# A change to a kernel

A Trainium2 kernel in Tile. Each change is traced through the code before it is run; then its result is given, and at the end why.

## The inputs

From the reference program:

~~~python
kernel_name = 'mk_gps_d1_gnn_r16_5ec06f'
~~~

The reference program's inputs, by name, type and shape:

~~~text
x: float32 [625, 768]
src: int32 [20625]
dst: int32 [20625]
edge_weight1: float32 [20625, 1]
L0_gnn_W_ah: float32 [768, 768]
L0_gnn_b_ah: float32 [768]
L0_gnn_W0: float32 [768, 768]
L0_gnn_a_src0: float32 [4, 192]
L0_gnn_a_dst0: float32 [4, 192]
L0_gnn_b0: float32 [768]
L0_gnn_W1: float32 [768, 768]
L0_gnn_a_src1: float32 [4, 192]
L0_gnn_a_dst1: float32 [4, 192]
L0_gnn_b1: float32 [768]
L0_gnn_W2: float32 [768, 768]
L0_gnn_a_src2: float32 [4, 192]
L0_gnn_a_dst2: float32 [4, 192]
L0_gnn_b2: float32 [768]
L0_gnn_W_out: float32 [2304, 768]
L0_gnn_b_out: float32 [768]
L0_mix_w_qkv: float32 [768, 2304]
L0_mix_w_proj: float32 [768, 768]
L0_mix_b_proj: float32 [768]
L0_ffn_W1_w: float32 [768, 2304]
L0_ffn_W1_b: float32 [2304]
L0_ffn_W2_w: float32 [768, 768]
L0_ffn_W2_b: float32 [768]
L0_ffn_r_w: float32 [768, 8]
L0_ffn_r_b: float32 [8]
L0_ffn_fc_w: float32 [8, 768, 3072]
L0_ffn_fc_b: float32 [8, 3072]
L0_ffn_proj_w: float32 [8, 3072, 768]
L0_ffn_proj_b: float32 [8, 768]
L0_ffn_ln1_w: float32 [768]
L0_ffn_ln1_b: float32 [768]
L0_ffn_ln2_w: float32 [768]
L0_ffn_ln2_b: float32 [768]
~~~

## The kernel

This version passes the check below. Parts that the changes do not touch are left out, as marked.

~~~python
from contextlib import ExitStack
import concourse.bass as bass
import concourse.tile as tile
from concourse import mybir
from concourse.masks import make_identity
from concourse._compat import with_exitstack
F32 = mybir.dt.float32
F16 = mybir.dt.float16
BF16 = mybir.dt.bfloat16
I32 = mybir.dt.int32
U32 = mybir.dt.uint32
AF = mybir.ActivationFunctionType
OP = mybir.AluOpType
AX = mybir.AxisListType
PSUM = bass.MemoryType.PSUM
DRAM = bass.MemoryType.DRAM
N = 625
D = 768
P = 128
TP = 125
NT = N // TP
NC = D // P
HALF = D // 2
NL = 3
GH = 4
GC = D // GH
NEXP = 8
FF = 4 * D
NF = FF // P
NH2 = 313
BANK = 512
EDGES = 20625
NEG = -1e30
@with_exitstack
def kernel_body(ctx: ExitStack, tc: tile.TileContext, a: dict, out: bass.AP):
    nc = tc.nc
    const = ctx.enter_context(tc.tile_pool(name="const", bufs=1))
    xpool = ctx.enter_context(tc.tile_pool(name="xpool", bufs=1))
    fms = ExitStack()
    small = ctx.enter_context(tc.tile_pool(name="small", bufs=4))
    dram = ctx.enter_context(tc.tile_pool(name="dram", bufs=1, space=DRAM))
    fm = fms.enter_context(tc.tile_pool(name="fm", bufs=1))
    wpool = fms.enter_context(tc.tile_pool(name="wpool", bufs=3))
# ... lines 44 to 56 left out
    def move_rows(engine, dst, src):
        engine.dma_start(dst[0:112], src[0:112])
        engine.dma_start(dst[112:TP], src[112:TP])
    def bcast_row(pool, vec, name):
        n = vec.shape[-1]
        t = pool.tile([P, n], F32, tag=name, name=name)
        nc.gpsimd.dma_start(t, vec.partition_broadcast(P))
        return t
# ... lines 65 to 70 left out
        ve = small.tile([TP, 1], F32, tag="ve", name=f"ve_{name}")
        nc.vector.tensor_scalar_add(ve, mv[:, 1:2], 1e-5)
        rs = small.tile([TP, 1], F32, tag="rs", name=f"rs_{name}")
        nc.gpsimd.tensor_tensor(rs, ve, mhalf[0:TP, 0:1], OP.pow)
        return mv, rs
    ident = const.tile([P, P], F32, name="ident")
    make_identity(nc, ident)
    mhalf = const.tile([P, NC], F32, name="mhalf")
    nc.vector.memset(mhalf, -0.5)
    esb = ExitStack()
    adj = esb.enter_context(tc.tile_pool(name="adj", bufs=1))
    AT = adj.tile([TP, NT, N], F32, name="AT")
    pse_ = ExitStack()
    psb = pse_.enter_context(tc.tile_pool(name="psb", bufs=4, space=PSUM))
    psm = pse_.enter_context(tc.tile_pool(name="psm", bufs=2, space=PSUM))
    def b1(name):
        return psb.tile([P, BANK], F32, tag="b1", name=name)
    def mm(name):
        return psm.tile([P, 2 * BANK], F32, tag="mm", name=name)
    def blocks(ps):
        return ps[:, 0:NT * P].rearrange("p (t n) -> p t n", t=NT)[:, :, 0:TP]
    es = ExitStack()
    apool = es.enter_context(tc.tile_pool(name="apool", bufs=1, reuse_waits="tile"))
    maskb = apool.tile([TP, NT, N], BF16, name="maskb")
    ohp = es.enter_context(tc.tile_pool(name="ohp", bufs=6, reuse_waits="tile"))
    mxp = es.enter_context(tc.tile_pool(name="mxp", bufs=1, reuse_waits="tile"))
    tc.mark_branch_hint_location("far", "LikelyTaken", engines=[
        mybir.EngineType.PE, mybir.EngineType.DVE, mybir.EngineType.Activation, mybir.EngineType.Pool, mybir.EngineType.SP])
    NJ = EDGES // TP
    NJ3 = NJ // 3
    SPREAD = 20
    idx_i = []
    loads = ExitStack()
    loads.enter_context(tc.manual_schedule(engines={mybir.EngineType.SP, mybir.EngineType.Activation}))
    for s, (name, eng) in enumerate((("src", nc.scalar), ("dst", nc.sync))):
        idx_i.append(mxp.tile([TP, N], I32, tag="row", name=f"{name}_i", bufs=3)[0:NJ3, 0:3 * TP])
        eng.dma_start(idx_i[s], a[name].rearrange("(q e) -> q e", q=NJ3))
    xs = xpool.tile([TP, NT, D], F32, name="xs")
    def load_x(t):
        move_rows(nc.scalar if t == 1 else nc.sync, xs[:, t, :], a["x"][t * TP:(t + 1) * TP, :])
# ... lines 111 to 118 left out
    brow0 = apool.tile([NC, P], F32, name="brow0")
    nc.scalar.dma_start(brow0, a["L0_gnn_b_ah"].rearrange("(c p) -> c p", p=P))
    loads.close()
    brow = apool.tile([60 - NC, P], F32, name="brow")
    def load_brow():
        r0 = 0
        for nm in ("L0_gnn_b0", "L0_gnn_b1", "L0_gnn_b2", "L0_ffn_W1_b", "L0_ffn_W2_b",
                   "L0_ffn_ln1_w", "L0_ffn_ln1_b", "L0_ffn_ln2_w", "L0_ffn_ln2_b"):
            v = a[nm] if nm != "L0_ffn_W1_b" else a[nm][2 * D:3 * D]
            nc.sync.dma_start(brow[r0:r0 + NC, :], v.rearrange("(c p) -> c p", p=P))
            r0 += NC
    iota = apool.tile([TP, N + 1], F16, name="iota")
    nc.gpsimd.iota(iota, pattern=[[1, N + 1]], base=0, channel_multiplier=0,
                   allow_small_or_imprecise_dtypes=True)
    far = apool.tile([TP, NJ], F32, name="far")
    nc.gpsimd.iota(far, pattern=[[1, NJ]], base=0, channel_multiplier=0,
                   allow_small_or_imprecise_dtypes=True)
    odd = mxp.tile([TP, N], F32, tag="qk", name="odd", bufs=3)[0:NJ3, 0:3 * TP]
    nc.gpsimd.iota(odd.rearrange("q (r e) -> q r e", r=3), pattern=[[2, 3], [0, TP]], base=1, channel_multiplier=6,
                   allow_small_or_imprecise_dtypes=True)
    A = apool.tile([TP, NT, N], F32, name="A")
    ones_col = const.tile([P, 1], F32, name="ones_col")
    nc.vector.memset(ones_col, 1.0)
    fetch = const.tile([P, 1], F32, name="fetch")
    nc.scalar.copy(fetch, ones_col)
    for b in range(NT):
        (nc.vector if b < 3 else nc.gpsimd).memset(A[:, b, :], 0.0)
# ... lines 146 to 156 stand in the diff
        xn = ohp.tile([P, D], F32, tag="xn", name=f"xn{t}", bufs=XB)[0:TP]
        nc.vector.tensor_scalar(xn, xs[:, t, :], mv[:, 0:1], rs, op0=OP.subtract, op1=OP.mult)
        return xn
    front = ExitStack()
    front.enter_context(tc.manual_schedule(engines={mybir.EngineType.PE, mybir.EngineType.Pool}))
    with tc.manual_schedule(engines={mybir.EngineType.DVE}):
        rf = [mxp.tile([P, N], F32, tag="kk", name=f"rf{s}", bufs=2)[0:NJ3, 0:3 * TP] for s in range(2)]
        nc.vector.scalar_tensor_tensor(odd, odd, -0.5 * PER, idx_i[1], op0=OP.mult, op1=OP.add)
        nc.vector.scalar_tensor_tensor(odd, odd, -1.0, odd, op0=OP.mult, op1=OP.max)
        far_s = small.tile([NJ3, 1], F32, tag="fs", name="far_s")
        nc.vector.tensor_reduce(far_s, odd, AX.X, OP.max)
        nc.vector.tensor_scalar(far_s, far_s, float(SPREAD), None, op0=OP.is_gt)
        ps = b1("psfar")
        nc.tensor.matmul(ps[0:1, 0:1], far_s, ones_col[0:NJ3], start=True, stop=True)
        missed = apool.tile([1, 1], I32, name="missed")
# ... lines 172 to 174 left out
        ps = []
        for s in range(2):
            ps.append(b1(f"ps_{s}"))
            for r in range(3):
                nc.tensor.transpose(ps[s][0:TP, r * NJ3:(r + 1) * NJ3], rf[s][:, r * TP:(r + 1) * TP], ident[0:NJ3, 0:NJ3])
        st = [row_stats(xs[:, t, :], f"x{t}") for t in range(2)]
        xn = [norm_rows(0, st[0])]
        for s, f in enumerate((src_f, dst_f)):
            nc.vector.tensor_copy(f.rearrange("p (q r) -> p r q", r=3), ps[s][0:TP, 0:NJ].rearrange("p (r q) -> p r q", r=3))
        xn.append(norm_rows(1, st[1]))
        nc.vector.scalar_tensor_tensor(far, far, -PER, dst_f, op0=OP.mult, op1=OP.add)
        nc.vector.tensor_scalar(far, far, -0.5 * PER, None, op0=OP.add)
        nc.vector.scalar_tensor_tensor(far, far, -1.0, far, op0=OP.mult, op1=OP.max)
        nc.vector.tensor_scalar(far, far, float(SPREAD), None, op0=OP.is_gt)
        src_b = apool.tile([TP, NJ], F32, name="src_b")
        nc.vector.tensor_scalar(src_b, src_f, -1.0, -0.5, op0=OP.mult, op1=OP.add)
        dst_all = apool.tile([TP, NJ], F32, name="dst_all")
        nc.vector.tensor_copy(dst_all, dst_f)
        nc.vector.scalar_tensor_tensor(dst_f, far, -2.0 * N, dst_f, op0=OP.mult, op1=OP.add)
        xn.append(norm_rows(2))
    ST = N + 1
    def by_signs(j):
        return j > 5 and j % 3 > 0
    def sources(j):
        os_ = ohp.tile([TP, ST], F16, tag="os", name=f"os{j}")
        if by_signs(j):
            nc.scalar.activation(os_, iota, AF.Sign, bias=src_b[:, j:j + 1])
# ... lines 202 to 217 stand in the diff
        nc.vector.tensor_add(far, far, dst_all)
        with tc.For_i(0, NJ, 1) as i:
            os_ = ohp.tile([TP, ST], F16, tag="os", name="os_far")[:, 0:N]
            nc.vector.tensor_scalar(os_, iota[:, 0:N], src_f[:, bass.ds(i, 1)], None, op0=OP.is_equal)
            od_ = ohp.tile([TP, ST], F16, tag="os", name="od_far")[:, 0:N]
            nc.vector.tensor_scalar(od_, iota[:, 0:N], far[:, bass.ds(i, 1)], None, op0=OP.is_equal)
            for b in range(NT):
                ps = mm(f"far{b}")
                for lo, hi in ((0, BANK), (BANK, N)):
                    nc.tensor.matmul(ps[0:TP, lo:hi], od_[:, b * TP:(b + 1) * TP], os_[:, lo:hi], start=True, stop=True)
                nc.vector.tensor_add(A[:, b, :], A[:, b, :], ps[0:TP, 0:N])
    ab = {}
    def load_vectors(l):
        for s, nm in enumerate(("a_src", "a_dst")):
            ab[l, s] = apool.tile([P, D], F32, tag=f"ab{s}", name=f"ab{l}{s}", bufs=1)
            nc.gpsimd.dma_start(ab[l, s], a[f"L0_gnn_{nm}{l}"].rearrange("h c -> (h c)").partition_broadcast(P))
    bcol = const.tile([P, 60], F32, name="bcol")
    B_AH, B_G, B_V, B_W2, LN1W, LN1B, LN2W, LN2B = 0, 6, 24, 30, 36, 42, 48, 54
    b_proj = bcast_row(apool, a["L0_mix_b_proj"], "b_proj")
    AHEAD = 7
# ... lines 238 to 264 stand in the diff
            pt = b1(f"ptx{t}_{c0}").rearrange("p (c n) -> p c n", c=4)
            for c in range(c0, c1):
                nc.tensor.transpose(pt[:, c - c0, 0:TP], xn[:, c * P:(c + 1) * P], ident[0:TP, 0:TP])
            nc.scalar.copy(xnT[:, c0:c1, t * TP:(t + 1) * TP], pt[:, 0:c1 - c0, 0:TP])
    wa = const.tile([P, NC, 2 * NL * GH], F32, name="wa")
    wal = {}
    def load_fold(n):
        if n >= NL * NC:
            return
        l, k = divmod(n, NC)
        if k == 0:
            load_vectors(l)
        wal[n] = ohp.tile([P, D], F32, tag="wal", name=f"wal{n}", bufs=3)
        nc.sync.dma_start(wal[n], a[f"L0_gnn_W{l}"][k * P:(k + 1) * P, :])
    def fold_vectors(n):
        load_fold(n + 2)
        l, k = divmod(n, NC)
        for s in range(2):
            for h in range(GH):
                jk = ohp.tile([P, GC], F32, tag="jk", name=f"jk{n}{s}{h}", bufs=2)
                col = s * NL * GH + l * GH + h
                nc.vector.tensor_tensor_reduce(
                    jk, wal[n][:, h * GC:(h + 1) * GC], ab[l, s][:, h * GC:(h + 1) * GC],
                    1.0, 0.0, OP.mult, OP.add, wa[:, k, col:col + 1])
    HV = ((0, NH2), (NH2, N))
    def half_product(name, w, c0, hv, halves=HV):
        ps = b1(name)
        lo, hi = halves[hv]
        for k in range(NC):
            nc.tensor.matmul(ps[:, 0:hi - lo], w[:, k, c0:c0 + P], xnT[:, k, lo:hi],
                             start=(k == 0), stop=(k == NC - 1))
        return ps[:, 0:hi - lo]
    x1T = big("x1T", 1)
    def x1_slice(c, hv):
        g, cc = divmod(c, 3)
        halves = ((0, 2 * TP), (2 * TP, N))
        ps = half_product(f"psx1_{c}{hv}", wah[g], cc * P, hv, halves)
# ... lines 302 to 310 left out
    tq4 = (home[:, 9:11], apool.tile([P, 1, NH2], F32, name="tq4"))
# ... lines 312 to 315 left out
    def load_pair(n):
# ... lines 317 to 319 left out
        w4 = wt[:, 0:2 * D].rearrange("p (r k c) -> p r k c", r=2, k=NC)
        for r, (s, c) in enumerate(pair_chunks(n)):
            nc.sync.dma_start(w4[:, r], wq[:, :, s, c * P:(c + 1) * P])
        more = wt[:, 2 * D:3 * D].rearrange("p (i k c) -> p i k c", i=2, k=3)
        A = {(r, h): w4[:, r, 3 * h:3 * h + 3, :] for r in range(2) for h in range(2)}
        mix[n] = dict(A=A, S={1: A[1, 0], 2: more[:, 0], 3: more[:, 1]})
    def pair_sum(n, i):
        if n >= len(PAIRS):
            return
        A, S = mix[n]["A"], mix[n]["S"]
        if i == 0:
            nc.vector.tensor_add(S[3], A[0, 0], A[1, 0])
        elif i == 1:
            nc.vector.tensor_add(S[1], A[1, 0], A[1, 1])
        elif i == 2:
            nc.vector.tensor_add(S[2], S[1], A[0, 0])
        else:
            t = ohp.tile([P, D], F32, tag="xn", name=f"s4p5_{n}", bufs=XB)
            S[4] = t[:, 0:HALF].rearrange("p (k c) -> p k c", k=3)
            mix[n]["p5"] = t[:, HALF:HALF + NH2]
            nc.vector.tensor_add(S[4], S[2], A[0, 1])
    def pair_step(n, i, j):
        q = mix[n]
        A, S = q["A"], q["S"]
        if i == 0:
            load_pair(n + 2)
            t = ohp.tile([P, D], F32, tag="xn", name=f"p1u_{n}", bufs=XB)
            q["p1"], q["u"] = t[:, 0:NH2], t[:, HALF:HALF + NH2]
            q["X"], q["Y"] = (b1(f"{nm}_q{n}")[:, 0:NH2] for nm in ("X", "Y"))
            if n % 3 < 2:
                q["to"] = [mxp.tile([P, N], F32, tag="qk", name=f"qk{n}_{s}", bufs=3) for s in range(2)]
            else:
                q["to"] = [yT[:, c, :] for s, c in pair_chunks(n)]
        if i == 3:
            q["Z"] = b1(f"Z_q{n}")[:, 0:NH2]
        to = q["to"]
        bank, st, mv, dst, first = (
            ("X", A[0, 0], xq[0, 0], q["p1"], True), ("Y", S[3], tq[3], to[1][:, NH2:N], True),
            ("X", S[2], tq[2], q["u"], False), ("Z", A[0, 1], xq[1, 0], to[0][:, 0:NH2], True),
            ("X", S[1], tq[1], q["p5"], False), ("Y", A[1, 1], None, to[1][:, 0:NH2], False),
            ("X", S[4], xq[1, 1], to[0][:, NH2:N], False))[i]
        ps = q[bank]
        for k in range(3):
            m = mv[:, k, :] if mv is not None else tq4[k // 2][:, k % 2, :]
            nc.tensor.matmul(ps, st[:, k, :], m, start=(first and k == 0), stop=(k == 2), skip_group_check=True)
        nc.scalar.copy(dst, ps[:, NH2 - (dst.shape[-1]):NH2])
# ... lines 366 to 368 left out
        if i == 3:
            later(j + AHEAD, lambda: nc.vector.tensor_add(to[0][:, 0:NH2], to[0][:, 0:NH2], q["p1"]))
        if i == 4:
            later(j + AHEAD, lambda: nc.vector.tensor_sub(to[1][:, NH2:N], to[1][:, NH2:N], q["p5"][:, 1:NH2]))
        if i == 5:
            later(j + AHEAD, lambda: nc.vector.tensor_sub(to[1][:, 0:NH2], to[1][:, 0:NH2], q["u"]))
        if i < 6:
            return
        if n % 3 == 2:
            for r, (s, c) in enumerate(pair_chunks(n)):
                later(j + AHEAD + r, lambda r=r, c=c: nc.vector.tensor_mul(to[r], to[r], mix["kk", c]))
            return
        c = pair_chunks(n)[0][1]
        sx = small.tile([P, 2, 2], F32, tag="sx", name=f"sx{c}")
        rn = small.tile([P, 2], F32, tag="rn", name=f"rn{c}")
        sn = small.tile([P, 2], F32, tag="sn", name=f"sn{c}")
        di = small.tile([P, 1], F32, tag="di", name=f"di{c}")
        cq = small.tile([P, 1], F32, tag="cq", name=f"cq{c}")
        def sums():
            for s in range(2):
                for m, f in ((1, AF.Copy), (0, AF.Square)):
                    jq = mxp.tile([P, N], BF16, tag="jq", name=f"jq{c}_{s}{m}", bufs=1)
                    nc.scalar.activation(jq, to[s], f, accum_out=sx[:, m, s:s + 1])
        def norms():
            kk = mix["kk", c] = mxp.tile([P, N], F32, tag="kk", name=f"kk{c}", bufs=2)
            nc.gpsimd.tensor_tensor(rn, sx[:, 0, :], mhalf[:, 0:2], OP.pow)
            nc.scalar.activation(kk, to[1], AF.Square, scale=rn[:, 1:2])
        def factor():
            kk = mix["kk", c]
            nc.vector.tensor_mul(sn, sx[:, 1, :], rn)
            nc.vector.tensor_scalar(di, sn[:, 0:1], sn[:, 1:2], float(N), op0=OP.mult, op1=OP.add)
            nc.vector.reciprocal(di, di)
            nc.vector.tensor_mul(cq, rn[:, 0:1], di)
            nc.vector.scalar_tensor_tensor(kk, to[0], cq, kk, op0=OP.mult, op1=OP.mult)
        later(j + AHEAD, sums)
        later(j + AHEAD + 3, norms)
        later(j + AHEAD + 6, factor)
# ... lines 406 to 410 left out
    asT = apool.tile([2 * NH, N], F32, name="asT")
    def terms(hv):
        lo, hi = HV[hv]
        ps = b1(f"psas{hv}")
        for k in range(NC):
            nc.tensor.matmul(ps[0:2 * NH, 0:hi - lo], wa[:, k, :], x1T[:, k, lo:hi], start=(k == 0), stop=(k == NC - 1))
        nc.scalar.copy(asT[:, lo:hi], ps[0:2 * NH, 0:hi - lo])
    def node_terms():
        nc.gpsimd.dma_start(row_d, asT)
        ps = b1("psad")
        for t in range(NT):
            nc.tensor.transpose(ps[0:TP, t * 2 * NH:(t + 1) * 2 * NH], asT[:, t * TP:(t + 1) * TP],
                                ident[0:2 * NH, 0:2 * NH])
        nc.scalar.copy(asd.rearrange("p t h -> p (t h)"), ps[0:TP, 0:NT * 2 * NH])
        nc.scalar.mul(as02, asd[:, :, 0:NH], 0.2)
    def head_row(p, half):
        row = mxp.tile([TP, N], F32, tag="row", name=f"row{p}_{half}", bufs=3)
        nc.gpsimd.dma_start(row, row_d[p].partition_broadcast(TP))
        return row
    def head_max(p, row, blks):
        for i in blks:
            jk = mxp.tile([TP, N], BF16, tag="jm", name=f"jm{p}_{i}", bufs=1)
            nc.vector.tensor_tensor_reduce(jk, row, maskb[:, i, :], 1.0, -3e38, OP.add, OP.max, mx[:, i, p:p + 1])
    work = [(2, lambda j, c=c, hv=hv: x1_slice(c, hv)) for hv in range(2) for c in range(NC)]
    work += [(len(steps), lambda j, n=n, steps=steps: [pair_step(n, i, j) for i in steps])
             for n in range(len(PAIRS)) for steps in ((0, 1), (2, 3), (4, 5, 6))]
    total = sum(w for w, fn in work)
    work = iter(work)
    def row_sums(i):
        if i == 0:
            nc.vector.tensor_sub(tq[1], xq[0, 0], xq[0, 1])
        elif i == 1:
            nc.vector.scalar_tensor_tensor(tq[2], tq[1], -1.0, xq[1, 1], op0=OP.mult, op1=OP.subtract)
# ... lines 444 to 454 left out
    def tile_work(j):
# ... lines 456 to 464 left out
            piece(j)
            n_done += size
        if j == 3:
            load_pair(0)
        if j in (14, 18, 22, 26):
            row_sums((j - 14) // 4)
        if j in (28, 29, 30, 31):
            pair_sum(0, j - 28)
        if j == 33:
            load_pair(1)
        if j in sums_at:
            pair_sum(*sums_at.pop(j))
        if 10 <= j < 10 + 4 * NL * NC and j % 4 == 2:
            fold_vectors((j - 10) // 4)
        if j in (84, 87):
            terms((j - 84) // 3)
        if j == 90:
            node_terms()
        if 92 <= j < 92 + 4 * NT and j % 4 == 0:
            t = (j - 92) // 4
            nc.vector.tensor_add(xs[:, t, :], xs[:, t, :], b_proj[0:TP])
        if j >= 97 and (j - 97) % 4 == 0 and p0 < NH:
            head_max(p0, rowt.pop(p0), range(2))
            p0 += 1
        if j >= 91 and len(rowt) < 3 and p0 + len(rowt) < NH:
            p = p0 + len(rowt)
            rowt[p] = head_row(p, 0)
    with tc.manual_schedule(engines={mybir.EngineType.DVE}):
        pb = b1("pb0")
        nc.tensor.transpose(pb[:, 0:NC], brow0, ident[0:NC, 0:NC])
        nc.scalar.copy(bcol[:, 0:NC], pb[:, 0:NC])
        for t in range(2):
            first_rows(t, xn[t])
        load_ah(1)
        load_brow()
        for i in range(3):
            next(work)[1](0)
        first_rows(2, xn[2])
# ... lines 503 to 506 left out
        pb = b1("pb")
        nc.tensor.transpose(pb[:, 0:60 - NC], brow, ident[0:60 - NC, 0:60 - NC])
        nc.scalar.copy(bcol[:, NC:], pb[:, 0:60 - NC])
    front.close()
    with tc.manual_schedule(engines={mybir.EngineType.DVE, mybir.EngineType.PE}):
        for j in range(6, NJ):
            tile_work(j)
        run_due(NJ + 100)
        wproj = {0: load_w(rows(a["L0_mix_w_proj"], 0, HALF), "wproj0")}
        pspr = {}
        def project(g, t):
            ps = pspr[g, t] = b1(f"pspr{g}_{t}")
            for k in range(NC):
# ... lines 520 to 525 stand in the diff
        nc.vector.tensor_sub(t1, b11, b12)
        nc.vector.scalar_tensor_tensor(t2, t1, -1.0, b22, op0=OP.mult, op1=OP.subtract)
        nc.vector.tensor_sub(t3, b12, b22)
        nc.vector.tensor_add(t4, t2, b21)
    def column_sums(wp, t):
        b_side(wp[0][:, 0:3], wp[1][:, 0:3], wp[0][:, 3:6], wp[1][:, 3:6], *(t[:, i] for i in range(4)))
    def node_sums(src, sv):
        a11, a21, a12, a22 = (src[:, 3 * j:3 * j + 3, 2 * TP * i:2 * TP * (i + 1)] for j in range(2) for i in range(2))
        nc.vector.tensor_add(sv[:, 0], a21, a22)
        nc.vector.tensor_add(sv[:, 1], sv[:, 0], a11)
        nc.vector.tensor_add(sv[:, 2], a11, a21)
        nc.vector.tensor_add(sv[:, 3], sv[:, 1], a12)
# ... lines 538 to 541 left out
    gp = gat.enter_context(tc.tile_pool(name="gp", bufs=1, reuse_waits="tile"))
    adn = asd[:, :, NH:2 * NH]
    nc.vector.tensor_add(mx, mx, adn)
    nc.vector.scalar_tensor_tensor(mx, mx, 0.2, mx, op0=OP.mult, op1=OP.max)
    r12 = const.tile([TP, NT, 2, NH], F32, name="r12")
    for t in range(NT):
        nc.vector.tensor_sub(r12[:, t, 0, :], adn[:, t, :], mx[:, t, :])
        nc.vector.scalar_tensor_tensor(r12[:, t, 1, :], adn[:, t, :], 0.2, mx[:, t, :],
                                       op0=OP.mult, op1=OP.subtract)
    hs, nodeT = {}, {}
    h_homes = list(range(15))
    def plain_block(ps, t, src, w, first=True, last=True):
        for k in range(NC):
            nc.tensor.matmul(ps[0:TP, 0:HALF], src[:, k, t * TP:(t + 1) * TP], w[:, k, :],
                             start=(first and k == 0), stop=(last and k == NC - 1))
    def h_tile(u, t):
        home = h_homes.pop(0)
        h = gp.tile([TP, 2, GC + 1], F32, tag=f"h{home}", name=f"h{u}_{t}")
        nc.gpsimd.memset(h[:, :, GC:GC + 1], 1.0)
        hs[u, t] = (h, home)
        return h[:, :, 0:GC]
    def layer_h(l):
# ... lines 564 to 570 left out
        def product(ps, st, mv, first):
            for k in range(3):
                nc.tensor.matmul(ps, st(k), mv(k), start=(first and k == 0), stop=(k == 2), skip_group_check=True)
# ... lines 574 to 581 left out
        def left():
            b_side(w[0][:, 0:3], w[1][:, 0:3], w[0][:, 3:6], w[1][:, 3:6], *ts)
            for i in range(2):
                al.append(b1(f"alh{l}{i}")[0:TP, 0:HALF])
                product(al[i], of_x(0, 0, i), of_w(0, 0), True)
                p1.append(gp.tile([TP, HALF], F32, tag="p1", name=f"p1h{l}{i}", bufs=2))
                nc.scalar.copy(p1[i], al[i])
            for i in range(2):
                product(al[i], of_x(0, 1, i), of_w(1, 0), False)
                nc.scalar.copy(h_tile(2 * l, i), two(al[i]))
        def last():
            for g in range(2):
                ps = b1(f"psh{l}{g}")
                plain_block(ps, NT - 1, x1T, w[g])
                nc.scalar.copy(h_tile(2 * l + g, NT - 1), two(ps[0:TP, 0:HALF]))
        def rest(i):
            be, ga, de = (b1(f"{nm}h{l}{i}")[0:TP, 0:HALF] for nm in ("be", "ga", "de"))
# ... lines 599 to 610 left out
        return left, last, lambda: list(rest(0)), lambda: list(rest(1)), rest
    def head_steps(p, pts):
        rb = gp.tile([TP, 2, N], F32, tag="rb", name=f"rb{p}", bufs=2)
        nc.gpsimd.dma_start(rb, rT_d[:, p, :].partition_broadcast(TP))
        def first(t):
            u1 = gp.tile([TP, N], F32, tag="u1", name=f"u{p}_{t}", bufs=2)
            nc.scalar.activation(u1, rb[:, 0, :], AF.Identity, bias=asd[:, t, p:p + 1])
            return u1
        u1 = first(0)
        for t in range(NT):
            pt = gp.tile([TP, N], F32, tag="pt", name=f"pt{p}_{t}", bufs=10)
            nc.vector.scalar_tensor_tensor(pt, rb[:, 1, :], as02[:, t, p:p + 1], u1, op0=OP.add, op1=OP.max)
            if t + 1 < NT:
                u1 = first(t + 1)
            nc.scalar.activation(pt, pt, AF.Exp)
            nc.vector.scalar_tensor_tensor(pt, pt, 1.0, AT[:, t, :], op0=OP.min, op1=OP.mult)
            pts.append(pt)
# ... lines 628 to 632 left out
    def head_agg(p, pts, node):
        u, hd = divmod(p, 2)
        for i in range(NT):
            ps = b1(f"psg{p}_{i}")
            for s in range(NT):
                nc.tensor.matmul(ps[0:TP, 0:GC + 1], pts[s][:, i * TP:(i + 1) * TP], hs[u, s][0][:, hd, :],
                                 start=(s == 0), stop=(s == NT - 1))
            den = small.tile([TP, 1], F32, tag="den", name=f"den{p}_{i}")
            nc.vector.tensor_scalar_add(den, ps[0:TP, GC:GC + 1], 1e-16)
            nc.vector.reciprocal(den, den)
            nc.scalar.activation(node[i][:, hd * GC:(hd + 1) * GC], ps[0:TP, 0:GC], AF.Copy, scale=den)
    def unit_out(u, node):
# ... lines 645 to 647 left out
        for j in range(3):
            c = g * 3 + j
            ps = mm(f"psnt{u}_{j}")
            for i in range(NT):
                nc.tensor.transpose(blocks(ps)[:, i, :], node[i][:, j * P:(j + 1) * P], ident[0:TP, 0:TP])
# ... lines 653 to 656 left out
    begin.enter_context(tc.manual_schedule(engines={mybir.EngineType.PE, mybir.EngineType.Activation, mybir.EngineType.DVE}))
# ... lines 658 to 665 left out
    for g in range(2):
        if g:
            wproj[g] = load_w(rows(a["L0_mix_w_proj"], g * HALF, (g + 1) * HALF), f"wproj{g}")
        for t in range(NT):
            if (g, t) not in pspr:
                project(g, t)
            ps = pspr[g, t]
            xd = xs[:, t, g * HALF:(g + 1) * HALF]
            nc.vector.tensor_add(xd, ps[0:TP, 0:HALF], xd)
    ps = mm("psrT")
    for t in range(NT):
        nc.tensor.transpose(blocks(ps)[0:2 * NH, t, :], r12[:, t, :, :].rearrange("p s h -> p (s h)"), ident[0:TP, 0:TP])
# ... lines 678 to 685 left out
    steps = head_steps(0, pts)
    first_rest = parts[4](0)
    next(steps)
    next(steps)
    next(first_rest)
    list(steps)
# ... lines 692 to 694 left out
    for p in range(NH):
        u, hd = divmod(p, 2)
        if hd == 0:
            node = [gp.tile([TP, HALF], F32, tag="node", name=f"node{u}_{t}", bufs=7) for t in range(NT)]
# ... lines 699 to 708 left out
    def row_products(name, pool, src, wp, s_, t, place, between=None):
# ... lines 710 to 718 left out
        def product(ps, i, sa, sb, first):
            for k in range(3):
                nc.tensor.matmul(ps, st(sa, k, i), mv(sb, k), start=(first and k == 0), stop=(k == 2),
                                 skip_group_check=True)
        def tmp(nm, i):
            return pool.tile([TP, HALF], F32, tag=nm, name=f"{nm}{i}_{name}", bufs=2)
        def put(tg, ps):
            dst, base = place(*tg)
            nc.vector.tensor_add(dst, ps, base)
        al, p1, m1 = [], [], mm(f"m1_{name}")
        for i in range(2):
            al.append((b1(f"al_{name}") if i == 0 else m1)[0:TP, 0:HALF])
            product(al[i], i, "a11", "b11", True)
            p1.append(tmp("p1", i))
            nc.scalar.copy(p1[i], al[i])
# ... lines 734 to 738 left out
        for i in range(2):
            if i == 0:
                be, ga, de = (b1(f"{nm}_{name}")[0:TP, 0:HALF] for nm in ("be", "ga", "de"))
            else:
                m2 = mm(f"m2_{name}")
                be, ga, de = m1[0:TP, BANK:BANK + HALF], m2[0:TP, 0:HALF], m2[0:TP, BANK:BANK + HALF]
# ... lines 745 to 752 left out
            dst = place(2 + i, 1)[0]
            nc.vector.tensor_sub(dst, dst, p5)
            product(ga, i, "s4", "b22", False)
            put((i, 1), ga)
            dst = place(i, 1)[0]
            nc.vector.tensor_add(dst, dst, u)
            product(de, i, "a22", "t4", False)
            put((2 + i, 0), de)
            dst = place(2 + i, 0)[0]
            nc.vector.tensor_sub(dst, dst, u)
    def w_out(l, g, pool=None):
        v = rows(a["L0_gnn_W_out"][l * D:(l + 1) * D, :], g * HALF, (g + 1) * HALF)
        if pool is None:
            return load_w(v, f"wout{g}_{l}")
        w = pool.tile([P, NC, HALF], F32, tag="wr", name=f"wout{g}_{l}", bufs=2)
# ... lines 768 to 773 left out
    wop = wos.enter_context(tc.tile_pool(name="wop", bufs=1, reuse_waits="tile"))
    wo.append([w_out(1, g, wop) for g in range(2)])
    acc = wop.tile([TP, NT, D], F32, name="acc")
    b_out = bcast_row(wop, a["L0_gnn_b_out"], "b_out")
    def fifth(ls):
        for g in range(2):
            ps = b1(f"pso{g}_{ls[0]}")
# ... lines 781 to 785 left out
    for l in range(NL):
# ... lines 787 to 789 left out
        if l == 1:
            wo.append([w_out(2, 0), w_out(2, 1)])
# ... lines 792 to 795 left out
    def to_cm(src, dst, t, name):
        ps = mm(name)
        p6 = ps[:, 0:NC * P].rearrange("p (c n) -> p c n", c=NC)
        for c in range(NC):
            nc.tensor.transpose(p6[:, c, 0:TP], src[:, c * P:(c + 1) * P], ident[0:TP, 0:TP])
        nc.scalar.copy(dst[:, :, t * TP:(t + 1) * TP], p6[:, :, 0:TP])
    xlT = big("xlT", 0)
    def next_rows(t):
        nc.vector.scalar_tensor_tensor(xs[:, t, :], acc[:, t, :], 0.0, xs[:, t, :], op0=OP.max, op1=OP.add)
        mv, rs = row_stats(xs[:, t, :], f"l{t}")
        xl = wop.tile([TP, D], F32, tag="xl", name=f"xl{t}", bufs=4)
        nc.vector.tensor_scalar(xl, xs[:, t, :], mv[:, 0:1], rs, op0=OP.subtract, op1=OP.mult)
# ... lines 808 to 815 left out
    fp = att.enter_context(tc.tile_pool(name="fp", bufs=1, reuse_waits="tile"))
    b_qk = bcast_row(fp, a["L0_ffn_W1_b"][0:2 * D], "b_qk")
# ... lines 818 to 823 left out
    qk = fp.tile([TP, NT, 2 * D], F32, name="qk_rows")
    scr = dram.tile([D, N], F32, name="scr")
    def sums_of_columns(name):
        return fp.tile([P, 4 * 3 * HALF], F32, tag="tv", name=name)
    def qk_rows(g):
# ... lines 829 to 836 left out
        def last_block():
            for i in range(2):
                ps = b1(f"psqk{g}{i}")
                plain_block(ps, NT - 1, xlT, w[i])
                dst, base = place(NT - 1, i)
                nc.vector.tensor_add(dst, ps[0:TP, 0:HALF], base)
        row_products(f"qk{g}", fp, xlT, w, sums, tw, place, last_block)
    prob = {}
    def scores(c):
        ps = b1(f"pss{c}")
        for t in range(NT):
            nc.tensor.matmul(ps[:, 0:P], qk[:, t, c * P:(c + 1) * P], qk[:, t, D + c * P:D + (c + 1) * P],
                             start=(t == 0), stop=(t == NT - 1))
        sc = prob[c] = fp.tile([P, P], F32, tag="sc", name=f"sc{c}", bufs=NC)
        nc.vector.scalar_tensor_tensor(sc, ps[:, 0:P], float(N) ** -0.5, hmask, op0=OP.mult, op1=OP.add)
        nm = small.tile([P, 1], F32, tag="nm", name=f"nm{c}")
        nc.vector.tensor_reduce(nm, sc, AX.X, OP.max, negate=True)
# ... lines 854 to 857 left out
    def turn(c):
        pt = b1(f"pst{c}")
        nc.tensor.transpose(pt[:, 0:P], prob[c], ident)
        scT = prob[c] = fp.tile([P, P], F32, tag="scT", name=f"scT{c}", bufs=NC)
        nc.scalar.copy(scT, pt[:, 0:P])
    tx = {}
    def value_sums():
        home = big("tx", 3).rearrange("p k n -> p (k n)")[:, 0:9 * NH2].rearrange("p (i k n) -> p i k n", i=3, k=3)
        tx.update({i: home[:, i - 1] for i in (1, 2, 3)})
        tx[4] = fp.tile([P, 2 * D], F32, tag="b_qk", name="tx4")[:, 0:3 * NH2].rearrange("p (k n) -> p k n", k=3)
        b_side(xlT[:, 0:3, VN[0]], xlT[:, 0:3, VN[1]], xlT[:, 3:6, VN[0]], xlT[:, 3:6, VN[1]], *(tx[i] for i in (1, 2, 3, 4)))
    def values(j):
        def A(r, h):
# ... lines 871 to 873 left out
        nc.vector.tensor_add(sw[:, 0], A(1, 0), A(1, 1))
        nc.vector.tensor_add(sw[:, 1], sw[:, 0], A(0, 0))
        nc.vector.tensor_add(sw[:, 2], A(0, 0), A(1, 0))
        nc.vector.tensor_add(sw[:, 3], sw[:, 1], A(0, 1))
        def product(ps, st, mv, first):
            for k in range(3):
                nc.tensor.matmul(ps, st[:, k, :], mv[:, k, :], start=(first and k == 0), stop=(k == 2), skip_group_check=True)
        al, be, ga, de = (b1(f"{nm}_v{j}")[:, 0:NH2] for nm in ("al", "be", "ga", "de"))
# ... lines 882 to 884 left out
        product(al, A(0, 0), xlT[:, 0:3, VN[0]], True)
        nc.scalar.copy(p1, al)
# ... lines 887 to 891 left out
        dst, b = put(1, 1)
        nc.vector.scalar_tensor_tensor(dst, de, b, p5, op0=OP.add, op1=OP.subtract)
        yield
        product(al, A(0, 1), xlT[:, 3:6, VN[0]], False)
        dst, b = put(0, 0)
        nc.scalar.activation(dst, al, AF.Identity, bias=b)
        product(ga, sw[:, 3], xlT[:, 3:6, VN[1]], False)
        dst, b = put(0, 1)
        nc.vector.scalar_tensor_tensor(dst, ga, b, u, op0=OP.add, op1=OP.add)
        product(de, A(1, 1), tx[4], False)
        dst, b = put(1, 0)
        nc.vector.scalar_tensor_tensor(dst, de, b, u, op0=OP.add, op1=OP.subtract)
        yield
    def weigh(c):
        po = mm(f"psoa{c}")
        for lo, hi in ((0, BANK), (BANK, N)):
            nc.tensor.matmul(po[:, lo:hi], prob[c], vT[:, c, lo:hi], start=True, stop=True)
# ... lines 909 to 911 left out
    o2 = scr.rearrange("c n -> (c n)").rearrange("(n c) -> n c", c=D)
    o2T = big("o2T", 1)
    def back(t):
        orow = fp.tile([TP, D], F32, tag="rowt", name=f"orow{t}", bufs=3)
# ... lines 916 to 926 left out
    for g in range(2):
        wv[g] = load_w(rows(a["L0_ffn_W1_w"], 2 * D + g * HALF, 2 * D + (g + 1) * HALF), f"w1v{g}")
# ... lines 929 to 931 left out
    steps = [s for j in range(3) for s in [values(j)] * 2]
# ... lines 933 to 936 left out
    for v in steps[0:2]:
        next(v)
    turn(3)
    for v in steps[2:4]:
# ... lines 941 to 946 left out
    next(steps[4])
    gather(3)
    to_cm(orow[0], o2T, 0, "pso20")
    w2.append(load_w(rows(a["L0_ffn_W2_w"], HALF, D), "w2_1"))
    next(steps[5])
# ... lines 952 to 960 left out
    nc.vector.tensor_tensor(rww, rw, bcol[:, LN1W:LN1W + NC].to_broadcast([P, NC, NEXP]), OP.mult)
    r_sums = const.tile([1, 2, NEXP], F32, name="r_sums")
    ps = b1("psrs")
# ... lines 964 to 969 left out
    def all_mean(v, n, name, bank=b1):
        ps = bank(f"psam_{name}")
# ... lines 972 to 975 left out
    def global_norm(stats, shift, wc, bc, ntot, name, bank=b1):
# ... lines 977 to 979 left out
        nc.vector.scalar_tensor_tensor(mv[:, 1:2], mv[:, 0:1], mv[:, 0:1], mv[:, 1:2], op0=OP.mult, op1=OP.add)
        am = all_mean(mv, 2, name, bank)
        gv = small.tile([P, 1], F32, tag="gv", name=f"gv_{name}")
        nc.vector.scalar_tensor_tensor(gv, am[:, 0:1], am[:, 0:1], am[:, 1:2], op0=OP.mult, op1=OP.subtract)
        nc.vector.tensor_scalar(gv, gv, -ntot / (ntot - 1.0), 1e-12, op0=OP.mult, op1=OP.add)
# ... lines 985 to 1000 left out
    for hv in range(2):
        lo, hi = HV[hv]
        for c in range(NC):
            g, cc = divmod(c, 3)
            ps = b1(f"psw2{hv}{c}")
            for k in range(NC):
                nc.tensor.matmul(ps[:, 0:hi - lo], w2[g][:, k, cc * P:(cc + 1) * P], o2T[:, k, lo:hi],
                                 start=(k == 0), stop=(k == NC - 1))
            nc.vector.scalar_tensor_tensor(hT[:, c, lo:hi], ps[:, 0:hi - lo], bcol[:, B_W2 + c:B_W2 + c + 1],
                                           xlT[:, c, lo:hi], op0=OP.add, op1=OP.add)
            nc.vector.bn_stats(st1[:, hv, c, :], hT[:, c, lo:hi])
# ... lines 1012 to 1021 left out
    gm, gr = global_norm(st1.rearrange("p a b c -> p (a b) c"), shift, LN1W, LN1B, float(N * D), "n1")
    ps_r = b1("psrt")
    for k in range(NC):
        nc.tensor.matmul(ps_r[0:1, 0:NEXP], chan[:, k, 0:1], rww[:, k, :], start=(k == 0), stop=(k == NC - 1))
    ps_w = b1("psidle")
    for i in range(9):
        nc.tensor.matmul(ps_w[:, 0:NH2], mean_w[0:TP], xs[:, i % NT, 0:NH2], start=True, stop=True)
    att.close()
    mp = ctx.enter_context(tc.tile_pool(name="mp", bufs=1, side="right", reuse_waits="tile"))
# ... lines 1031 to 1033 left out
    nc.vector.scalar_tensor_tensor(lg, r_sums[:, 0, :], ngm, ps_r[0:1, 0:NEXP], op0=OP.mult, op1=OP.add)
    nc.vector.scalar_tensor_tensor(lg, lg, gr[0:1], r_sums[:, 1, :], op0=OP.mult, op1=OP.add)
# ... lines 1036 to 1043 left out
    first_sums.enter_context(tc.manual_schedule(engines={mybir.EngineType.DVE}))
    for c in range(NC):
        if c in (2, 5):
            nc.scalar.activation(x3[:, c, 0:N], hT[:, c, :], AF.Identity, bias=gbi[:, c:c + 1], scale=gsc[:, c:c + 1])
        else:
            nc.vector.tensor_scalar(x3[:, c, 0:N], hT[:, c, :], gsc[:, c:c + 1], gbi[:, c:c + 1],
                                    op0=OP.mult, op1=OP.add)
    fms.close()
    pse_.close()
    moe = ExitStack()
    ep = moe.enter_context(tc.tile_pool(name="ep", bufs=1, reuse_waits="tile"))
    psq = ctx.enter_context(tc.tile_pool(name="psq", bufs=8, space=PSUM, reuse_waits="tile"))
# ... lines 1056 to 1070 left out
    def seven(name, ws, b, parts=False):
        def product(ps, s, blk, first):
            n = 3 * len(ws)
            for k in range(n):
                nc.tensor.matmul(ps[:, 0:NH2], ws[k // 3][:, s, k % 3, :], b[blk](k),
                                 start=(first and k == 0), stop=(k == n - 1), skip_group_check=True)
        def bank(nm):
            return psq.tile([P, BANK], F32, tag="q", name=f"{nm}_{name}")
        def tmp(nm):
            return ep.tile([P, NH2], F32, tag=nm, name=f"{nm}_{name}", bufs=2)
        al, be, ga, de = bank("al"), bank("be"), bank("ga"), bank("de")
        product(al, A11, "11", True)
        p1 = tmp("p1")
        nc.scalar.copy(p1, al[:, 0:NH2])
# ... lines 1085 to 1104 left out
    HF = NF // 2
    def fc_weights(k, f, sums=True):
        fcw = a["L0_ffn_fc_w"][bass.ds(ex[k], 1), :, :].rearrange("e (k p) f -> p (e k) f", p=P)
        return load_quarters(f"wf{k}_{f}", lambda i, j: fcw[:, 3 * j:3 * j + 3, (f + HF * i) * P:(f + HF * i + 1) * P], sums)
    w_next = fc_weights(0, 0, False)
    ex.append(nc.sync.value_load(tix[0:1, 1:2], min_val=0, max_val=NEXP - 1))
    def gates():
# ... lines 1112 to 1120 left out
        ps = psq.tile([P, BANK], F32, tag="q", name="pstv")
# ... lines 1122 to 1125 left out
        for k in range(2):
# ... lines 1127 to 1129 left out
            ps = psq.tile([P, BANK], F32, tag="q", name=f"pser{k}")
            nc.tensor.transpose(ps[:, 0:NF + NC], er, ident[0:NF + NC, 0:NF + NC])
            ec = mp.tile([P, NF + NC], F32, tag="ec", name=f"ec{k}", bufs=2)
            nc.vector.tensor_copy(ec, ps[:, 0:NF + NC])
            ebc.append(ec)
        pbias = mp.tile([P, NC], F32, name="pbias")
        nc.vector.tensor_scalar_mul(pbias, ebc[0][:, NF:], vals[:, 0:1])
        nc.vector.scalar_tensor_tensor(pbias, ebc[1][:, NF:], vals[:, 1:2], pbias, op0=OP.mult, op1=OP.add)
# ... lines 1138 to 1141 left out
    nc.vector.scalar_tensor_tensor(xt[:, 1], xt[:, 0], -1.0, x3[:, 3:6, NB], op0=OP.mult, op1=OP.subtract)
# ... lines 1143 to 1152 left out
    for c in range(NC):
        nc.gpsimd.tensor_scalar(dg[:, c, :], ident, bcol[:, LN2W + c:LN2W + c + 1], None, op0=OP.mult)
    ln2w = bcast_row(mp, a["L0_ffn_ln2_w"], "ln2w")
    nvals = mp.tile([P, 1], F32, name="nvals")
    GU = 6
    for k in range(2):
        prw = a["L0_ffn_proj_w"][bass.ds(ex[k], 1), :, :].rearrange("e (f p) c -> p (e f) c", p=P)
        for u0 in range(0, HF, GU):
            hb = []
            for f in range(u0, u0 + GU):
                w, w_next = w_next or fc_weights(k, f), None
                cs = seven(f"f{k}_{f}", [w], bx)
# ... lines 1165 to 1169 left out
                h = [ep.tile([P, NH2], F32, tag=f"h{q}", name=f"h{q}_{k}_{f}", bufs=GU + 2) for q in range(4)]
# ... lines 1171 to 1173 left out
                t = [ep.tile([P, NH2], F32, tag=f"t{q}", name=f"t{q}_{k}_{f}", bufs=GU + 2) for q in (1, 2, 4)]
                b_side(*h, t[0], t[1], h[1], t[2])
                hb.append(dict(zip(("11", "t3", "21", "22", "t1", "t2", "t4"), h + t)))
            bh = {q: (lambda i, q=q: hb[i][q]) for q in hb[0]}
            if (k, u0) == (1, 0):
                ln2b = ep.tile([P, 7, 3, P], F32, tag="wq", name="ln2b", bufs=4).rearrange("p i k c -> p (i k c)")[:, 0:D]
                nc.sync.dma_start(ln2b, a["L0_ffn_ln2_b"].partition_broadcast(P))
                for t in range(NT):
                    nc.vector.tensor_add(xs[:, t, :], xs[:, t, :], ln2b[0:TP])
            for c in range(3):
                ws = []
                for g in range(GU // 3):
                    f = u0 + 3 * g
                    ws.append(load_quarters(f"wp{k}_{u0}_{c}_{g}", lambda i, j: prw[:, f + HF * j:f + HF * j + 3, (c + 3 * i) * P:(c + 3 * i + 1) * P]))
                last = k == 1 and u0 + GU == HF
                cs = seven(f"p{k}_{u0}_{c}", ws, bh, parts=last and c == 2)
                for q in range(4):
                    cc = c + 3 * (q // 2)
                    lo, hi = (0, NH2) if q % 2 == 0 else (NH2, N)
                    dst, src = zT[:, cc, lo:hi], cs[q]
# ... lines 1194 to 1204 left out
    fp = ctx.enter_context(tc.tile_pool(name="fp", bufs=1, reuse_waits="tile"))
# ... lines 1206 to 1211 left out
    for at in ["am", early[0]] + late[0:3] + early[1:] + late[3:]:
# ... lines 1213 to 1223 left out
    ends.enter_context(tc.manual_schedule(engines={mybir.EngineType.PE}))
    for at in early:
        z_rows(*at, dg, True)
    gm, gr = global_norm(st2, shift, LN2W, LN2B, float(N * D), "n2", lambda nm: banks["am"])
    for at in late[0:4]:
        x_rows(*at)
    ends.enter_context(tc.manual_schedule(engines={mybir.EngineType.DVE, mybir.EngineType.Activation,
                                                   mybir.EngineType.Pool, mybir.EngineType.SP}))
# ... lines 1232 to 1246 left out
    for i, at in enumerate([next(w) for w in (e, l, l, e, l, l, e, l, l, e)]):
        t, g = at
        ps, dst = banks[at][0:TP, 0:HALF], fin[:, t, half(g)]
        if at in early:
# ... lines 1251 to 1280 left out
~~~

## The check

Each version is built for the chip and then run in the instruction-level simulator with its race detector on. The run must end, and the outputs must be finite and agree with the reference within bounds. A version can fail by a data race, a semaphore race, a deadlock, NaN or inf, wrong values, a read of memory that it has not written, or a refusal by the build. The simulator fills memory that was never written with NaN and refuses most reads of bytes that still belong to an earlier tile. Tile gives a tile its slot at its first write; tiles of one tag take their slots in the order in which the code first writes them, while other ready work may be reordered; a deadlock over slots is found when the kernel is built. The race detector takes semaphore waits and drains, with what follows from them, as order. Queue order serves between TensorE's matmuls and transposes, except in the row-tile case below; on another engine it does not order a compute instruction's write after an earlier compute instruction's read, whatever the distance. It also counts as data races, when nothing orders them, two engines on one PSUM bank and 32-partition quadrant, reads included; two matmuls from different row tiles of one tiling mode into one bank and quadrant; and two Pool instructions in which different Q7 cores both read or both write the same 16 partitions, the cores being counted from each operand's start partition. A wait on an engine's compute instruction covers its earlier compute instructions. Most reads of SBUF or PSUM bytes last written under another tensor's name are refused, padding included.

## Change 1, to the kernel above

~~~diff
--- before.py
+++ after.py
@@ -146,11 +146,15 @@
     src_f = apool.tile([TP, NJ], F32, name="src_f")
     dst_f = apool.tile([TP, NJ], F32, name="dst_f")
     PER = N * TP / EDGES
-    def blocks_of(j):
+    BASE = (0, 72, 144, 216, 284, 356, 428, N - TP)
+    def window_of(j):
         mid = PER * j + 0.5 * PER
-        return [b for b in range(NT) if b * TP <= mid + SPREAD + 1 and (b + 1) * TP - 1 >= mid - SPREAD - 1]
-    last_of = {b: max(j for j in range(NJ) if b in blocks_of(j)) for b in range(NT)}
-    first_of = {b: min(j for j in range(NJ) if b in blocks_of(j)) for b in range(NT)}
+        lo, hi = max(0, mid - SPREAD - 1), min(N - 1, mid + SPREAD + 1)
+        w = min(w for w in range(len(BASE)) if hi <= BASE[w] + TP - 1)
+        assert BASE[w] <= lo
+        return w
+    tiles_of = {w: [j for j in range(NJ) if window_of(j) == w] for w in range(len(BASE))}
+    windows_of = {b: [w for w in range(len(BASE)) if BASE[w] < (b + 1) * TP and b * TP < BASE[w] + TP] for b in range(NT)}
     XB = 3
     def norm_rows(t, stats=None):
         mv, rs = stats or row_stats(xs[:, t, :], f"x{t}")
@@ -202,16 +206,19 @@
         else:
             nc.vector.tensor_scalar(os_, iota, src_f[:, j:j + 1], None, op0=OP.is_gt)
         return os_
-    def count(ps, b, os_, dst, j, first, last):
-        od_ = ohp.tile([TP, TP], F16, tag="od", name=f"od{j}_{b}")
+    def count(ps, w, os_, dst, j, first, last):
+        od_ = ohp.tile([TP, TP], F16, tag="od", name=f"od{j}")
         if by_signs(j):
-            nc.vector.tensor_scalar(od_, iota[:, b * TP:(b + 1) * TP], dst[:, j:j + 1], 0.5, op0=OP.is_equal, op1=OP.mult)
+            nc.vector.tensor_scalar(od_, iota[:, BASE[w]:BASE[w] + TP], dst[:, j:j + 1], 0.5, op0=OP.is_equal, op1=OP.mult)
         else:
-            nc.vector.tensor_scalar(od_, iota[:, b * TP:(b + 1) * TP], dst[:, j:j + 1], None, op0=OP.is_equal)
+            nc.vector.tensor_scalar(od_, iota[:, BASE[w]:BASE[w] + TP], dst[:, j:j + 1], None, op0=OP.is_equal)
         for lo, hi in ((0, BANK), (BANK, ST)):
             nc.tensor.matmul(ps[0:TP, lo:hi], od_, os_[:, lo:hi], start=first, stop=last)
     for b in range(NT):
         nc.gpsimd.tensor_copy(A[:, b, b * TP:(b + 1) * TP], ident[0:TP, 0:TP])
+    shift_w = apool.tile([TP, 3 * TP], F16, name="shift_w")
+    nc.gpsimd.memset(shift_w, 0.0)
+    nc.gpsimd.tensor_copy(shift_w[:, TP:2 * TP], ident[0:TP, 0:TP])
     again = nc.values_load(missed[0:1, 0:1], min_val=0, max_val=1)
     with tc.If(again, preferred_fallthrough_block=True, label="far"):
         nc.vector.tensor_scalar(far, far, 2.0 * N, -2.0 * N, op0=OP.mult, op1=OP.add)
@@ -238,27 +245,45 @@
     due = {}
     def later(j, fn):
         due.setdefault(j, []).append(fn)
-    def adjacency(b, ps):
-        nc.vector.tensor_sub(A[:, b, :], A[:, b, :], ps[0:TP, 0:N])
-        nc.vector.tensor_add(A[:, b, :], A[:, b, :], ps[0:TP, 1:ST])
+    cnt, win, ps_b = {}, {}, {}
+    def block_products(b):
+        ps_b[b] = []
+        for lo, hi in ((0, BANK), (BANK, N)):
+            ps = b1(f"psb{b}_{lo}")
+            for w in windows_of[b]:
+                d = TP - (BASE[w] - b * TP)
+                nc.tensor.matmul(ps[0:TP, 0:hi - lo], shift_w[:, d:d + TP], win[w][:, lo:hi], start=(w == windows_of[b][0]),
+                                 stop=(w == windows_of[b][-1]))
+            ps_b[b].append((lo, hi, ps))
+    def adjacency(b):
+        for lo, hi, ps in ps_b[b]:
+            nc.vector.tensor_add(A[:, b, lo:hi], A[:, b, lo:hi], ps[0:TP, 0:hi - lo])
         nc.vector.tensor_scalar(maskb[:, b, :], A[:, b, :], 0.5, NEG, op0=OP.is_lt, op1=OP.mult)
-        if b < NT - 1:
-            transposed(b)
     def transposed(b):
         for s0, s1 in ((0, 3), (3, NT)):
             pt = b1(f"psA{b}_{s0}").rearrange("p (s n) -> p s n", s=4)
             for s in range(s0, s1):
                 nc.tensor.transpose(pt[0:TP, s - s0, 0:TP], A[:, b, s * TP:(s + 1) * TP], ident[0:TP, 0:TP])
             nc.scalar.copy(AT[:, s0:s1, b * TP:(b + 1) * TP], pt[0:TP, 0:s1 - s0, 0:TP])
-    cnt = {}
+    def window_counts(w):
+        win[w] = ohp.tile([TP, 2 * D], F16, tag="xn", name=f"win{w}", bufs=3)[:, 0:N]
+        nc.vector.tensor_sub(win[w], cnt[w][0:TP, 1:ST], cnt[w][0:TP, 0:N])
+    def finish_block(b, j):
+        later(j + AHEAD + 2, lambda: block_products(b))
+        later(j + 2 * AHEAD + 2, lambda: adjacency(b))
+        later(j + 2 * AHEAD + 3, lambda: transposed(b))
     def count_edges(j):
         os_ = sources(j)
-        for b in blocks_of(j):
-            if j == first_of[b]:
-                cnt[b] = mm(f"cnt{b}")
-            count(cnt[b], b, os_, dst_f, j, j == first_of[b], j == last_of[b])
-            if j == last_of[b]:
-                later(j + AHEAD, lambda b=b: adjacency(b, cnt[b]))
+        w = window_of(j)
+        first, last = tiles_of[w][0], tiles_of[w][-1]
+        if j == first:
+            cnt[w] = mm(f"cnt{w}")
+        count(cnt[w], w, os_, dst_f, j, j == first, j == last)
+        if j == last:
+            later(j + AHEAD, lambda: window_counts(w))
+            for b in range(NT - 1):
+                if w == windows_of[b][-1]:
+                    finish_block(b, j)
     xnT = big("xnT", 0)
     def first_rows(t, xn):
         for c0, c1 in ((0, 4), (4, NC)):
@@ -520,6 +545,9 @@
                 nc.tensor.matmul(ps[0:TP, 0:HALF], yT[:, k, t * TP:(t + 1) * TP], wproj[g][:, k, :],
                                  start=(k == 0), stop=(k == NC - 1))
         project(0, 0)
+        block_products(NT - 1)
+        adjacency(NT - 1)
+        project(0, 1)
         transposed(NT - 1)
     assert next(work, None) is None and p0 == NH
     def b_side(b11, b12, b21, b22, t1, t2, t3, t4):
~~~

### Trace

1. The diff, hunk by hunk.
 - Hunk 1 replaces `blocks_of`, `last_of` and `first_of` by eight 125-row windows at `BASE`, with `tiles_of` and `windows_of`.
 - Hunk 2 lets `count` build one `od` tile per edge tile and adds `shift_w` [125, 375] F16 in `apool`, written on Pool.
 - Hunk 3 adds `block_products` (PSUM tag `b1`, reads `shift_w` and `win`), splits `adjacency` and `transposed`, and adds `window_counts`, which takes `win` from `ohp` tag `xn`, `bufs=3`, and reads `cnt` from PSUM tag `mm`.
 - Hunk 4 finishes block 4 after the loop, between `project` calls.

2. Does every edge tile fit a window? `PER` is 625*125/20625 = 3.788, `NJ` is 165, mid is 3.788j + 1.894, and the half width is 21. Window w ends at `BASE[w]+124`, so the limits on mid are 103, 175, 247, 319, 387, 459, 531, and then the rest. The last j of each window is 26, 45, 64, 83, 101, 120, 139 and 164. At j = 27, mid is 104.2, so lo is 83.2, at least 72. At j = 84, mid is 320.1, so lo is 299.1, at least 284. At j = 140, lo is 511.2, at least 500. The asserts hold for these, and the other windows leave similar margins.

3. Which windows feed each block? The test is `BASE[w] < (b + 1) * TP and b * TP < BASE[w] + TP`.
 - b = 0: w 0, 1.
 - b = 1: bases 72, 144, 216, so w 1, 2, 3.
 - b = 2: base below 375 and above 125, so 144, 216, 284, 356, which is w 2, 3, 4, 5.
 - b = 3: bases 284, 356, 428, so w 4, 5, 6.
 - b = 4: w 6, 7.
 Block 2 needs four windows at once, a number to carry into the slot count.

4. Are the shift slices in range and right? `d = TP - (BASE[w] - b * TP)`. For b = 2, w = 5, d is 125 - 106 = 19. For b = 2, w = 2, d is 125 + 106 = 231, and 231 + 125 = 356, inside 375. `shift_w[k, d+m]` is one where d + m - 125 = k, so m = k + BASE - 125b, the wanted row. Both Pool writes of `shift_w` precede its reads and Tile orders them. The products are F16 by F16 into one `b1` bank, 512 or 113 columns, one accumulation group per bank. That closes.

5. Does PSUM tag `mm` with two buffers hold? `cnt[w]` is first written at the first j of w and last read by `window_counts(w)` at last + 7. For w = 0 that is j 33, while `cnt[1]` starts at 27. `cnt[2]` starts at 46, long after `cnt[0]` is released. At most two are live; the tag suffices in the loop.

6. Are the operands of `window_counts` legal? The line is `nc.vector.tensor_sub(win[w], cnt[w][0:TP, 1:ST], cnt[w][0:TP, 0:N])`, and both tensor inputs are slices of the same PSUM tile. The Trainium skill's PSUM page states that a VectorE instruction may take at most one tensor input from PSUM, and that with two the second is read as zeros with no error. The removed `adjacency` used two instructions, each with one PSUM input. On the chip, `win` would hold the cumulative count instead of the difference, hence wrong values. Whether the builder refuses the instruction is not decided by a printed line.

7. How long does each `win` live in tag `xn`? `win[w]` is written at last + 7, that is j 33, 52, 71, 90, 108, 127, 146 and in the final `run_due`. Block products run at the last window's last j + 9: block 0 at 54, block 1 at 92, block 2 at 129, block 3 at 148. So `win[2]` lives from 71 to 129, since block 2 reads it. `win[3]` lives from 90 to 129, `win[4]` from 108 to 148 and `win[5]` from 127 to 148.

8. Can `win[5]` obtain a slot at j 127? The tag has `bufs=3` on each request. At that write `win[2]`, `win[3]` and `win[4]` are all unreleased, because `block_products(2)` at j 129 reads each of them. Within that function the loop is over halves outside and windows inside: for (0, 512) the matmuls read windows 2, 3, 4, 5, then for (512, 625) they read 2, 3, 4, 5 again. The second read of `win[2]` stands on PE after the first read of `win[5]`. PE and DVE follow the written order in `tc.manual_schedule(engines={mybir.EngineType.DVE, mybir.EngineType.PE})`. So `win[5]` waits for a slot, the slot waits for `block_products(2)`, and that function waits for `win[5]`. The cycle holds even if nothing else used the tag.

9. Do other users of the tag ease or worsen it? `p1u_{n}` and `s4p5_{n}` in `pair_step` and `pair_sum` use tag `xn` of the same pool, `XB = 3`. A pair holds both together: `q["u"]` is read after step 5, and `S[4]` is read in step 6. From j 90 on, `win[2]` and `win[3]` occupy two slots until 129, leaving at most one for a pair that needs two. Any pair whose steps fall there already jams earlier. The exact j depends on the left-out lines of `tile_work`. Either way the pressure only rises.

10. The last hunk: `block_products(NT - 1)` uses w 6 and 7, `run_due(NJ + 100)` has written `win[7]` before it, and `adjacency` precedes `transposed`. `project(0, 1)` is skipped later by `if (g, t) not in pspr`. No separate fault appears there.

11. Weighing. Two faults stand: the double PSUM input, which would give wrong numbers at run time, and the slot cycle on tag `xn`, with four live `win` tiles in three slots. The slot cycle is certain on every schedule and is met while the kernel is being built, before any value is computed. A builder refusal of the two PSUM inputs remains a smaller possibility. The forecast is a deadlock over slots.

Verdict before the run: it deadlocks (chance of passing: 3 in 100).

### Result

The version was refused by the build.

~~~text
AssertionError: tensor_tensor: in0 and in1 cannot both be in PSUM; an instruction reads at most one non-scalar input from PSUM (copy one to SBUF first)
  line 483, in tile_work: run_due(j)
  line 478, in run_due: fn()
  line 283, in <lambda>: later(j + AHEAD, lambda: window_counts(w))
  line 270, in window_counts: nc.vector.tensor_sub(win[w], cnt[w][0:TP, 1:ST], cnt[w][0:TP, 0:N])
~~~

## Trying a fix

Step 6 found this fault: the message's `in0` and `in1` are the slices `1:ST` and `0:N` of PSUM tile `cnt[w]` in `window_counts`. One slice must reach SBUF first. Steps 7 and 8 name the slot fault in tag `xn`, mended with it.

~~~diff
--- before.py
+++ after.py
@@ -267,9 +267,10 @@
             nc.scalar.copy(AT[:, s0:s1, b * TP:(b + 1) * TP], pt[0:TP, 0:s1 - s0, 0:TP])
     def window_counts(w):
-        win[w] = ohp.tile([TP, 2 * D], F16, tag="xn", name=f"win{w}", bufs=3)[:, 0:N]
-        nc.vector.tensor_sub(win[w], cnt[w][0:TP, 1:ST], cnt[w][0:TP, 0:N])
+        win[w] = ohp.tile([TP, ST], F16, tag="os", name=f"win{w}")[:, 0:N]
+        nc.vector.tensor_copy(win[w], cnt[w][0:TP, 1:ST])
+        nc.vector.tensor_sub(win[w], win[w], cnt[w][0:TP, 0:N])
     def finish_block(b, j):
         later(j + AHEAD + 2, lambda: block_products(b))
-        later(j + 2 * AHEAD + 2, lambda: adjacency(b))
+        later(j + AHEAD + 2, lambda: adjacency(b))
         later(j + 2 * AHEAD + 3, lambda: transposed(b))
     def count_edges(j):
~~~

Each subtraction now has one PSUM input. Tag `os` has six slots; at most four `win` tiles and one source tile need them. Moving `adjacency` to last + 9 writes block 1's mask at j 92, before `head_max` at 97, and frees both `b1` banks before a pair needs `Z`. Small half-integers should stay exact in F16. Left-out uses of `b1` around `project(0, 1)`, and SBUF space, remain risks. Chance of passing: 77 in 100.

The patched version was refused by the build.

~~~text
ValueError: Not enough space for pool "mxp" with 22.25 kb per partition, max_allocated=0 in MemoryType.SB. There was 22.0625 kb per partition left
  Pool allocated at kernel.py:96
  line 1307, in kernel: kernel_body(tc, aps, out)
~~~

### A second try, on top of the first

The run shows that the first fault is gone: `window_counts` no longer stops the build, and a space fault that it hid now shows. The message says that `mxp` asks for 22.25 kb per partition with 22.0625 kb left, 0.1875 kb or 192 bytes short. The change set this off with `shift_w`, 3 * 125 F16 values in `apool`, 750 bytes, padded to 768. The first patch added no room: tag `os` kept its size, and `xn` is set by its F32 rows of 3072 bytes. A repair can free 192 bytes in these pools. `count` now writes one `od` tile per edge tile instead of one per block, and its matmuls follow in the same call, yet `od` still takes the six buffers of `ohp`, 256 bytes each. Four buffers free 512 bytes and touch no table or count.

~~~diff
--- before.py
+++ after.py
@@ -208,5 +208,5 @@
         return os_
     def count(ps, w, os_, dst, j, first, last):
-        od_ = ohp.tile([TP, TP], F16, tag="od", name=f"od{j}")
+        od_ = ohp.tile([TP, TP], F16, tag="od", name=f"od{j}", bufs=4)
         if by_signs(j):
             nc.vector.tensor_scalar(od_, iota[:, BASE[w]:BASE[w] + TP], dst[:, j:j + 1], 0.5, op0=OP.is_equal, op1=OP.mult)
~~~

The 512 freed bytes cover the missing 192 with 320 left. Each `od` tile is released by the matmuls written right after it, so four slots cannot close a cycle. The allocation failure may still have hidden a later fault: the two held `project` banks beside left-out uses of `b1`, or a left-out reader of `maskb` for blocks 2 or 3 ahead of their later writes. Chance of passing: 77 in 100.

The patched version passed the check.

The run confirms the three edits together: operands, slots and space pass the check; it was not run on a chip. The patch cures the fault. It gives up two `od` buffers and the seven iterations between `block_products` and `adjacency`. No run tested the move to tag `os`, or that of `adjacency`, alone. "frees both `b1` banks before a pair needs `Z`" guessed at left-out lines of `tile_work`.

## Why change 1 failed

The rule that decides is the builder's operand check, the same limit that the Trainium skill's PSUM page gives for VectorE. For `tensor_tensor`, as here, it acts as the instruction is traced; slots are given out only on leaving the context. The removed `adjacency` was protected by making the difference in two instructions, each with one PSUM input beside `A` in SBUF.

The second fault is one of space: a pool is refused when its tags, each times its buffers, exceed what the earlier open pools leave. `mxp` comes after `apool` and `ohp`, so a tile added to `apool` is paid for there.

On a chip. The build refuses this version, so no program exists and nothing reaches a chip.

On a chip. The build refuses this version, so no program exists and nothing reaches a chip.

The trace in hindsight. Step 6 found the very line and rule, then read the failure as wrong values, saying that the builder's refusal "is not decided by a printed line". The check's own text counts "a refusal by the build" among the failures. Step 11 then ranked the slot cycle first because it is met "while the kernel is being built". It did not compare the stages: this operand check acts as the call is traced, slots are given out later.

The counts in steps 2, 3 and 7 hold. The cycle of step 8 looks real but was not run: at j = 127 `win[5]` needs a fourth slot. The patched version lacks it, since `win` takes tag `os` with six slots.

No step added up the bytes of `shift_w`, and the first try did not either. Nor did a step visit the two `b1` banks held from `block_products` to `adjacency`: beside X, Y and Z of `pair_step` they make five for four slots, likely a second cycle, not run. Nor did one set `adjacency(1)`, due at j = 99, against `head_max`, which reads block 1 of `maskb` from j = 97. The patched version runs `adjacency` right after its products, which puts block 1 at j = 92.

To carry over. When a change adds or rewrites a VectorE `tensor_tensor` instruction, as in merging two instructions into one, check the memory of both inputs; two from PSUM are refused as the call is traced, which comes before any deadlock over slots. Then add up the bytes of each new tile, since a first refusal can hide a pool that no longer fits.
